# A change to a kernel

A Trainium2 kernel in raw Bass. Each change is traced through the code before it is run; then its result is given, and at the end why.

## The inputs

The reference program's inputs, by name, type and shape:

~~~text
x: float32 [16, 56, 128]
ctx_512: float32 [16, 1500, 64]
L0_xattn_ln1_g: float32 [128]
L0_xattn_ln1_b: float32 [128]
L0_xattn_ln2_g: float32 [128]
L0_xattn_ln2_b: float32 [128]
L0_xattn_a1_wq: float32 [16, 128, 32]
L0_xattn_a1_wk: float32 [16, 128, 32]
L0_xattn_a1_wv: float32 [16, 128, 32]
L0_xattn_a1_li1_w: float32 [512, 128]
L0_xattn_a1_li1_b: float32 [128]
L0_xattn_a1_lnx_g: float32 [128]
L0_xattn_a1_lnx_b: float32 [128]
L0_xattn_a1_lny_g: float32 [128]
L0_xattn_a1_lny_b: float32 [128]
L0_xattn_a1_ln3_g: float32 [128]
L0_xattn_a1_ln3_b: float32 [128]
L0_xattn_a1_li2_w: float32 [128, 512]
L0_xattn_a1_li2_b: float32 [512]
L0_xattn_a1_li3_w: float32 [512, 128]
L0_xattn_a1_li3_b: float32 [128]
L0_xattn_a2_wq: float32 [16, 128, 32]
L0_xattn_a2_wk: float32 [16, 64, 32]
L0_xattn_a2_wv: float32 [16, 64, 32]
L0_xattn_a2_li1_w: float32 [512, 128]
L0_xattn_a2_li1_b: float32 [128]
L0_xattn_a2_lnx_g: float32 [128]
L0_xattn_a2_lnx_b: float32 [128]
L0_xattn_a2_lny_g: float32 [64]
L0_xattn_a2_lny_b: float32 [64]
L0_xattn_a2_ln3_g: float32 [128]
L0_xattn_a2_ln3_b: float32 [128]
L0_xattn_a2_li2_w: float32 [128, 512]
L0_xattn_a2_li2_b: float32 [512]
L0_xattn_a2_li3_w: float32 [512, 128]
L0_xattn_a2_li3_b: float32 [128]
L0_ffn_w_gate: float32 [8, 128]
L0_ffn_W1: float32 [8, 128, 512]
L0_ffn_b1: float32 [8, 512]
L0_ffn_W2: float32 [8, 512, 128]
L0_ffn_b2: float32 [8, 128]
L1_xattn_Wq: float32 [128, 128]
L1_xattn_bq: float32 [128]
L1_xattn_Wk: float32 [64, 128]
L1_xattn_bk: float32 [128]
L1_xattn_Wv: float32 [64, 128]
L1_xattn_bv: float32 [128]
L1_xattn_Wo: float32 [128, 128]
L1_xattn_bo: float32 [128]
L1_ffn_Wg: float32 [128, 8]
L1_ffn_bg: float32 [8]
L1_ffn_W1: float32 [8, 128, 512]
L1_ffn_b1: float32 [8, 512]
L1_ffn_W2: float32 [8, 512, 128]
L1_ffn_b2: float32 [8, 128]
~~~

## The kernel

This version passes the check below. Parts that the changes do not touch are left out, as marked.

~~~python
from contextlib import ExitStack
import concourse.bass as bass
from concourse import mybir
F32 = mybir.dt.float32
F32R = mybir.dt.float32r
ALU = mybir.AluOpType
ACT = mybir.ActivationFunctionType
AX = mybir.AxisListType
NB, SQ, CH = 16, 56, 128
NTOK = NB * SQ
TP = 112
NT = NTOK // TP
CTX_C = 64
NE, HID = 8, 512
NF = HID // 128
EPS = 1e-5
class Kit:
    def __init__(self, nc, ctx):
        self.nc, self.ctx = nc, ctx
        self.shared_sems, self.chains = {}, {}
    def sb(self, name, shape, dt=F32):
        return self.ctx.enter_context(self.nc.sbuf_tensor(name, shape, dt))
    def sem(self, name):
        return self.ctx.enter_context(self.nc.semaphore(name))
    def shared(self, name, adds):
        if name not in self.shared_sems:
            self.shared_sems[name] = [self.sem(name), 0]
        sem, base = self.shared_sems[name]
        self.shared_sems[name][1] += adds
        return sem, base
# ... lines 31 to 34 left out
class Chain:
    def __init__(self, eng, sem, n=0, record=None):
        self.eng, self.sem, self.n, self.record = eng, sem, n, record
    def then(self, ins):
        self.n += 1
        if self.record is not None:
            self.record[1] = self.n
        ins.then_inc(self.sem, 1)
        self.eng.wait_ge(self.sem, self.n)
# ... lines 44 to 47 left out
def layer_norm(nc, K, name, X, XA, outs=(), affine=None, prefetch=None):
# ... lines 49 to 53 left out
    xa_ready, xa0 = K.shared("ln_xa", 4)
# ... lines 55 to 57 left out
    def copy_out(eng, out, half, bank):
        dst, gain, bias = out
        src, d = K.ps[:, bank + half, 0:448], dst[:, 448 * half:448 * half + 448]
# ... lines 61 to 66 left out
    with nc.Block() as block:
# ... lines 68 to 72 left out
        def _(dve):
            for half in range(2):
# ... lines 75 to 83 left out
                nc.vector.tensor_scalar(rstd[0:TP, 0, t], mv[0:TP, t, 1], EPS, None, ALU.add).then_inc(var_ready, 1)
# ... lines 85 to 91 left out
            if affine is not None:
                dst, gain, bias = affine
                for half in range(2):
                    t = slice(HT * half, HT * half + HT)
                    dve.wait_ge(xa_ready, xa0 + 2 * half + 2)
                    nc.vector.tensor_tensor(dst[0:TP, t, :], XA[0:TP, t, :], over_tiles(gain, HT),
                                            ALU.mult).then_inc(gain_done, 1)
# ... lines 99 to 106 left out
        def _(pool):
            for half in range(2):
                t = slice(HT * half, HT * half + HT)
                pool.wait_ge(var_ready, var0 + half + 1)
                nc.gpsimd.tensor_tensor(rstd[0:TP, 1, t], rstd[0:TP, 0, t], K.mhalf12[0:TP, 0:HT],
                                        ALU.pow).then_inc(rstd_ready, 1)
                pool.wait_ge(rstd_ready, rstd0 + half + 1)
        if outs:
            @block.tensor
            def _(pe):
                for o in range(len(outs)):
                    for n in range(NT):
                        if o == 0 and n % 2 == 0:
                            pe.wait_ge(xa_ready, xa0 + n // 2 + 1)
# ... lines 121 to 129 left out
def fold_query_weights(nc, K, name, WQ, WK, nchunk, mask, M, WQT, WKM, bq=None, qbias=None):
# ... lines 131 to 133 left out
    qb_ready = K.sem(f"{name}_qb") if bq is not None else None
    with nc.Block() as block:
        @block.tensor
        def _(pe):
# ... lines 138 to 152 left out
            if bq is not None:
# ... lines 154 to 159 left out
        def _(dve):
            o = K.chain(dve, "fold_chain")
            for c in range(nchunk):
# ... lines 163 to 166 left out
                o.then(nc.vector.tensor_copy(K.wkt[:, :], K.ps[:, 0, 128:192]))
                nc.vector.tensor_tensor(WKM[:, :, :], over_tiles(K.wkt[:, :], nh),
                                        mask.unsqueeze(2).broadcast_to([128, nh, 64]),
                                        ALU.mult).then_inc(wkm_ready, 1)
                dve.wait_ge(wkm_ready, c + 1)
                dve.wait_ge(m_ready, c + 1)
                for b in range(max(1, nh * 64 // 512)):
                    w = min(512, nh * 64)
                    k = w // 64
                    for half in range(2):
                        last = nc.vector.tensor_copy(
                            M[:, nh * c + k * b:nh * c + k * b + k, 64 * half:64 * half + 64],
                            K.ps[:, 1 + b, 0:w].rearrange("p (h c) -> p h c", h=k))
                last.then_inc(m_copied, 1)
# ... lines 181 to 191 stand in the diff
            for W, src in ((WQ, xT), (WK, yT)):
                for c in range(4):
                    for half in range(2):
                        if k >= 8:
                            pe.wait_ge(proj_copied, k - 7)
                        nc.tensor.matmul(K.ps[:, k % 8, 0:448], W[:, 128 * c:128 * c + 128],
                                         src[:, 448 * half:448 * half + 448],
# ... lines 199 to 201 left out
        def _(act):
            for k in range(16):
                dst, c, half = (qT, kT)[k // 8], k % 8 // 2, k % 2
# ... lines 205 to 215 left out
    def wait_from_second(eng, sem, p, value):
        if not isinstance(p, int) or value > 0:
# ... lines 218 to 227 left out
    with nc.Block() as block:
        @block.gpsimd
        def _(pool):
            def emit(p, par, lag, cur):
                if cur:
                    e = E[par][0:120, :, 0:SQ]
                    pool.wait_ge(sum_done, p + 1)
                    nc.gpsimd.tensor_tensor(e, e, over_tiles(K.mask[0:120, :], H), ALU.mult).then_inc(mask_done, 1)
# ... lines 236 to 281 left out
        def _(dve):
# ... lines 283 to 291 left out
            def emit(p, par, lag, cur):
# ... lines 293 to 298 left out
                if lag:
# ... lines 300 to 302 left out
                    nc.vector.tensor_tensor(before, before, SM[0:120, :].unsqueeze(2).broadcast_to([120, H, SQ]),
                                            ALU.mult).then_inc(norm_done, 1)
                if cur:
# ... lines 306 to 308 left out
                    nc.vector.tensor_reduce(mx, sc, axis=AX.X, op=ALU.max).then_inc(mx_done, 1)
                    dve.wait_ge(mx_done, p + 1)
                    wait_from_second(dve, tr_done, p, 2 * p - 2)
                    nc.vector.tensor_tensor(E[par][0:120, :, 0:SQ].rearrange("p (b h) t -> p b h t", b=2), sc,
                                            mx.unsqueeze(3).broadcast_to([120, 2, 8, SQ]),
                                            ALU.subtract).then_inc(sub_done, 1)
                    if not isinstance(p, int) or p + 1 < NT:
                        slices(p + 1)
                if cur:
# ... lines 318 to 320 left out
                    nc.vector.tensor_reduce(SM[0:120, :], E[par][0:120, :, 0:SQ], axis=AX.X,
                                            op=ALU.add).then_inc(sum_done, 1)
                    dve.wait_ge(sum_done, p + 1)
                    nc.vector.reciprocal(SM[0:120, :], SM[0:120, :]).then_inc(rec_done, 1)
# ... lines 325 to 327 left out
        def _(act):
            def emit(p, par, lag, cur):
                if lag:
                    wait_from_second(act, o_done, p, 2 * p - 2)
                    for u in range(2):
                        act.wait_ge(v_done, 2 * p - 1 + u)
                        nc.scalar.copy(VS[0:120, u, :], K.ps[0:120, (6, 2)[u], 0:512]).then_inc(v_copied, 1)
                if cur:
                    act.wait_ge(sub_done, p + 1)
                    nc.scalar.activation(E[par][0:120, :, 0:SQ], E[par][0:120, :, 0:SQ], ACT.Exp,
                                         scale=scale).then_inc(ex_done, 1)
# ... lines 339 to 349 left out
def normalise_attention(nc, K, name, Zall, oT, sel, vbias, zt, rzt, prefetch=None):
# ... lines 351 to 363 left out
    with nc.Block() as block:
# ... lines 365 to 377 left out
        def _(pe):
            pe.wait_ge(rec_done, k0 + 1)
            nc.tensor.transpose(K.ps[0:112, 0, 0:128], Zall[:, :], K.ident[:, :]).then_inc(zt_done, 1)
# ... lines 381 to 391 left out
        def _(dve):
            nc.vector.reciprocal(Zall[:, :], Zall[:, :]).then_inc(rec_done, 1)
# ... lines 394 to 400 left out
            nc.vector.tensor_tensor(RL, rz, RH.bitcast(F32), ALU.subtract).then_inc(rl_done, 1)
            for k in range(2 * nchunk):
# ... lines 403 to 405 left out
                nc.vector.tensor_tensor(oT[:, c, cols], oT[:, c, cols], K.ps[:, 1 + k % 2, 0:448],
                                        ALU.mult).then_inc(bc_used, 1)
                if vbias is not None:
                    dve.wait_ge(bc_used, bc0 + k + 1)
                    nc.vector.tensor_scalar(oT[:, c, cols], oT[:, c, cols], vbias, None, ALU.add)
def project_and_add(nc, K, name, dst, terms, bias, srcT, W):
# ... lines 412 to 414 left out
    with nc.Block() as block:
        @block.gpsimd
        def _(pool):
            o = Chain(pool, base_done, base0)
            o.then(nc.gpsimd.tensor_tensor(dst[0:TP, :, :], terms[0][0:TP, :, :], over_tiles(bias), ALU.add))
            for t in terms[1:]:
                o.then(nc.gpsimd.tensor_tensor(dst[0:TP, :, :], dst[0:TP, :, :], t[0:TP, :, :], ALU.add))
        @block.tensor
        def _(pe):
            for n in range(NT):
                for c in range(nchunk):
                    last = nc.tensor.matmul(K.ps[0:TP, n // 4, 128 * (n % 4):128 * (n % 4) + 128],
                                            srcT[:, c, TP * n:TP * n + TP], W[:, c, :],
# ... lines 428 to 430 left out
        @block.vector
        def _(dve):
            dve.wait_ge(base_done, base0 + len(terms))
            for half in range(2):
# ... lines 435 to 443 stand in the diff
                f, half = k % NF, k // NF
                nc.tensor.matmul(K.ps[:, k, 0:448], W[:, 128 * f:128 * f + 128],
                                 xT[:, 448 * half:448 * half + 448], start=True, stop=True).then_inc(h_done, 1)
        @block.scalar
        def _(act):
            for k in range(2 * NF):
                f, half = k % NF, k // NF
                act.wait_ge(h_done, h0 + k + 1)
                nc.scalar.activation(hT[:, f, 448 * half:448 * half + 448], K.ps[:, k, 0:448], ACT.Gelu,
                                     bias=bias[:, f:f + 1])
class ExpertLoader:
    def __init__(self, nc, W1_dram, W2_dram, Wb1, Wb2, w1_loaded, w2_loaded):
        self.W1, self.W2, self.Wb1, self.Wb2 = W1_dram, W2_dram, Wb1, Wb2
        self.w1_loaded, self.w2_loaded = w1_loaded, w2_loaded
    def first(self, sp, e, u):
        sp.dma_start(self.Wb1[:, u, :], self.W1[bass.ds(e, 1), :, :].rearrange("e c h -> (e c) h")
                     ).then_inc(self.w1_loaded[u], 16)
    def second(self, sp, e, u):
        sp.dma_start(self.Wb2[:, u, :, :], self.W2[bass.ds(e, 1), :, :].rearrange("e (f p) d -> (e p) f d", p=128)
                     ).then_inc(self.w2_loaded[u], 16)
def mixture(nc, K, name, X, xT, gate_w, gate_b, top, b1c, b2, load, Wb1, Wb2, hT, bufs):
    G, G2, EQ, SMALL, CW, CWT = bufs
# ... lines 466 to 473 left out
    XH, XL = K.YH[:, 0, 0:NTOK], K.YH[:, 1, 0:NTOK]
    W1H = K.YL[:, 0, 0:2 * HID].rearrange("p (u h) -> p u h", u=2)
    W1L = K.YL[:, 1, 0:2 * HID].rearrange("p (u h) -> p u h", u=2)
# ... lines 477 to 501 left out
    def dve_token_parts(dve):
        nc.vector.tensor_copy(XH, xT[:, :]).then_inc(xh_done, 1)
        dve.wait_ge(xh_done, k0 + 1)
        nc.vector.tensor_tensor(XL, xT[:, :], XH.bitcast(F32), ALU.subtract)
    def dve_gates(dve):
# ... lines 507 to 523 left out
        nc.vector.tensor_tensor(g, g, bc(0), ALU.subtract).then_inc(sub_done, 1)
# ... lines 525 to 531 left out
        else:
# ... lines 533 to 535 left out
            nc.vector.tensor_tensor(cw, cw, g, ALU.mult).then_inc(cw_done, 1)
# ... lines 537 to 545 left out
    with nc.Block() as block:
# ... lines 547 to 556 left out
        def _(pe):
# ... lines 558 to 568 left out
            def output(t, v):
                u, half = divmod(v, 2)
                pe.wait_ge(g_done, 16 * t + 4 * v + 4)
                if half == 0:
                    pe.wait_ge(load.w2_loaded[u], 16 * t + 16)
# ... lines 574 to 595 left out
        def _(act):
            def turn(t):
                for v in range(UNITS):
# ... lines 599 to 603 left out
                    for f in range(NF):
                        act.wait_ge(h_done, 16 * t + 4 * v + f + 1)
                        nc.scalar.activation(hT[:, v % 2, f, :], K.ps[:, f, 0:448], ACT.Gelu,
                                             bias=B1S[:, u, f:f + 1]).then_inc(g_done, 1)
# ... lines 608 to 613 left out
        def _(dve):
# ... lines 615 to 617 left out
            def columns(t, u):
# ... lines 619 to 624 left out
                dve.wait_ge(load.w1_loaded[u], 16 * t + 16)
                nc.vector.tensor_copy(W1H[:, u, :], Wb1[:, u, :]).then_inc(wh_done, 1)
                dve.wait_ge(wh_done, 2 * t + u + 1)
                nc.vector.tensor_tensor(W1L[:, u, :], Wb1[:, u, :], W1H[:, u, :].bitcast(F32),
                                        ALU.subtract).then_inc(split_done, 1)
            def turn(t, last_turn=False):
                for v in range(UNITS):
# ... lines 632 to 641 left out
                    for i in range(4):
                        n = 4 * half + i
                        last = nc.vector.scalar_tensor_tensor(
                            X[0:TP, n, :], K.ps[0:TP, 4 + v % 2, 128 * i:128 * i + 128],
                            CWS[0:TP, u, n:n + 1], X[0:TP, n, :], ALU.mult, ALU.add)
# ... lines 647 to 656 left out
BLOCKS = 7
# ... lines 658 to 660 left out
TT = 125
NTT = 12
GC = GT * TT
# ... lines 664 to 671 left out
def misc_at(m, lag, nxt):
    if m in (1, 2, 3):
        return ("y", 0, m - 1)
    if m in (8, 9, 10) and nxt:
        return ("y", 1, m - 8)
    if m in Q_STEPS and nxt:
        return ("q", 0, Q_STEPS.index(m))
# ... lines 679 to 698 stand in the diff
    sc_done = sem("sc_done")
    mxp_done, mx_done = sem("mxp_done"), sem("mx_done")
    ex_shared, ex_done = sem("ex_shared"), sem("ex_done")
    tr_done = sem("tr_done")
    cp = [sem(f"cp{g}") for g in range(GROUPS)]
# ... lines 704 to 710 stand in the diff
            emit(p, True, True, True)
        emit(7, True, True, False)
        emit(8, True, False, False)
    def pe_free_t_bank(pe, p, m, g, misc, lag, cur, nxt):
# ... lines 715 to 721 left out
        before = misc_at(m - 1, lag, nxt) if g == 0 and m > 0 and cur else None
# ... lines 723 to 736 left out
    def pe_y_transposes(beta, par, g, bank):
        for j in range(GT):
            last = nc.tensor.transpose(ps[:, bank, TT * j:TT * j + TT], yt[:, par, GT * g + j, :],
                                       ident[0:TT, 0:TT])
        last.then_inc(yT_done, 1)
    def pe_q(p_next, k, bank):
        for h in range(4):
            last = nc.tensor.matmul(ps[:, bank, 112 * h:112 * h + 112], M[:, 4 * k + h, :],
                                    xT[:, bass.ds(112 * p_next, 112)], start=True, stop=True)
        last.then_inc(q_done, 1)
    def pe_o(bank):
        for h in range(16):
            if nchunk == 4:
                j, c, first, final = h % 4, h // 4, True, True
            else:
                j, c, first, final = h // 4, 0, h % 4 == 0, h % 4 == 3
# ... lines 753 to 775 left out
    def pe_pair(pe):
        def emit(p, lag, cur, nxt):
            for m in range(STEPS if cur else BLOCKS):
                par, i = divmod(m, BLOCKS)
                n = 14 * p + m
                for g in range(GROUPS):
# ... lines 782 to 791 left out
                    if g == 2:
                        misc = misc_at(m, lag, nxt)
                        if misc and (cur or misc[0] == "o"):
# ... lines 795 to 797 left out
                            if kind == "y":
                                beta = 2 * p + 1 + mp
                                if with_ln:
                                    pe.wait_ge(yn_done, beta + 1)
                                else:
                                    pe.wait_ge(y_loaded[(1 + mp) % 2], 16 * (beta - (1 + mp) % 2) + 32)
# ... lines 804 to 809 left out
                    if cur:
                        if i == 0 and g == 0:
                            pe.wait_ge(ql_done, 2 * p + par + 1)
                            pe.wait_ge(yl_done, 2 * p + par + 1)
# ... lines 814 to 831 left out
    def copy_group(eng, copy, p, m, g, lag):
        slot = 3 * m + g
        n2 = 14 * p + m - 2
        par, i = divmod((m - 2) % STEPS, BLOCKS)
# ... lines 836 to 840 left out
        copy(PT[0:TT, par, GT * g:GT * g + GT, 128 * i:128 * i + 128],
             ps[0:TT, t_bank(slot), :].rearrange("p (j c) -> p j c", j=GT)).then_inc(cp[g], 1)
    def act_pair(act):
        def emit(p, lag, cur, nxt):
            for m in range(STEPS if cur else BLOCKS):
# ... lines 846 to 849 left out
                if (cur and m >= 1) or (lag and m == 0):
# ... lines 851 to 856 left out
                    nc.scalar.activation(P[:, pm % 2, 2 * GC:3 * GC], ps[:, 2, 0:GC], ACT.Exp,
                                         bias=NM[:, pm:pm + 1], scale=scale,
                                         accum_out=ZP[:, pm, 0:1]).then_inc(ex_shared, 1)
                    b = (pm % 2) * 3
                    nc.scalar.activation(P[:, pm % 2, 0:2 * GC].rearrange("p (a b) -> p a b", a=2),
                                         ps[:, b:b + 2, 0:GC], ACT.Exp, bias=NM[:, pm:pm + 1],
                                         scale=scale, accum_out=ZP[:, pm, 1:2]).then_inc(ex_done, 1)
# ... lines 864 to 866 left out
                if misc and (cur or misc[0] == "o"):
# ... lines 868 to 873 left out
                    elif kind == "o":
                        act.wait_ge(o_done, p)
                        nc.scalar.copy(oT[:, :, bass.ds(112 * (p - 1), 112)],
# ... lines 877 to 886 left out
    def act_y_copy(act, beta, k, bank, first):
        act.wait_ge(yT_done, 3 * beta + k + 1)
        if not first:
            act.wait_ge(yl_done, beta)
        nc.scalar.copy(YF[:, GC * k:GC * k + GC], ps[:, bank, 0:GC]).then_inc(yT_copied, 1)
    def act_q_copy(act, p, k, bank, first):
        act.wait_ge(q_done, 4 * p + k + 1)
        if not first:
# ... lines 895 to 897 left out
    def dve_q_copy(dve, p, k, bank, first):
        dve.wait_ge(q_done, 4 * p + k + 1)
        if not first:
            dve.wait_ge(ql_done, 2 * p)
        nc.vector.tensor_tensor(QF[:, 4 * k:4 * k + 4, :],
                                ps[:, bank, 0:448].rearrange("p (h t) -> p h t", h=4),
                                qbias[:, 4 * k:4 * k + 4].unsqueeze(2).broadcast_to([128, 4, 112]),
                                ALU.add).then_inc(q_copied, 1)
# ... lines 906 to 909 left out
        nc.vector.tensor_copy(Q[:, par, :].rearrange("p (h s) -> p h s", h=16),
                              QF[:, :, 56 * par:56 * par + 56]).then_inc(qh_done, 1)
    def dve_y_high(dve, beta, par, old):
        dve.wait_ge(yT_copied, 3 * beta + 3)
# ... lines 914 to 929 stand in the diff
                par, i = divmod(m, BLOCKS)
                n = 14 * p + m
                if cur and m == 0:
                    dve_q_high(dve, p, 1, lag)
                if nxt and m == 12:
                    dve_q_high(dve, p + 1, 0, True)
                if cur and m == 4:
                    dve_y_high(dve, 2 * p + 1, 1, lag)
# ... lines 938 to 946 stand in the diff
                    b = (m % 2) * 3
                    dve.wait_ge(sc_done, 3 * n + 2)
                    nc.vector.tensor_reduce(MP[:, m, 0:1], ps[:, b:b + 2, 0:GC], axis=AX.XY, op=ALU.max)
                    dve.wait_ge(sc_done, 3 * n + 3)
                    nc.vector.tensor_reduce(MP[:, m, 1:2], ps[:, 2, 0:GC], axis=AX.X,
                                            op=ALU.max).then_inc(mxp_done, 1)
                    dve.wait_ge(mxp_done, n + 1)
                    nc.vector.tensor_scalar(NM[:, m:m + 1], MP[:, m, 0:1], MP[:, m, 1:2], -scale,
                                            ALU.max, ALU.mult).then_inc(mx_done, 1)
                misc = misc_at(m, lag, nxt)
# ... lines 957 to 969 stand in the diff
            o.pool.wait_ge(sc_done, 21 * (beta - 1))
        nc.gpsimd.tensor_tensor(YL[:, par, :], YF[:, :], YH[:, par, :].bitcast(F32),
                                ALU.subtract).then_inc(yl_done, 1)
        o.pool.wait_ge(yl_done, beta + 1)
    def pool_q_low(o, beta, p, par):
        o.pool.wait_ge(qh_done, beta + 1)
        nc.gpsimd.tensor_tensor(Q[64:128, par, :].rearrange("p (h s) -> p h s", h=16),
                                QF[64:128, :, 56 * par:56 * par + 56],
                                Q[64:128, par, :].rearrange("p (h s) -> p h s", h=16).bitcast(F32),
                                ALU.subtract).then_inc(ql_done, 1)
        o.pool.wait_ge(ql_done, beta + 1)
    def pool_yv(o, beta, par, old):
        if with_ln:
            o.pool.wait_ge(yn_done, beta + 1)
        else:
            o.pool.wait_ge(y_loaded[par], 16 * (beta - par) + 32)
        if old:
            o.pool.wait_ge(pv_done, 2 * beta - 2)
        nc.gpsimd.tensor_tensor(yv[:, par, :, :], yt[:, par, :, 0:64], K.zero_bc, ALU.add).then_inc(yv_done, 1)
        o.pool.wait_ge(yv_done, beta + 1)
    def pool_z(o, beta, par):
        o.pool.wait_ge(ex_done, 7 * beta + 7)
# ... lines 992 to 1031 stand in the diff
                    pool_q_low(o, beta + 1, p, 1)
                if cur:
                    pool_yv(o, beta, par, lag)
# ... lines 1035 to 1047 stand in the diff
        @block.sync
        def _(sp):
# ... lines 1050 to 1061 stand in the diff
                    if with_ln:
                        sp.wait_ge(yn_done, k - 1)
                    else:
                        sp.wait_ge(yv_done, k - 1)
                        sp.wait_ge(yT_done, 3 * k - 3)
                    load(k, par)
        @block.tensor
        def _(pe):
# ... lines 1070 to 1073 left out
            if with_ln:
                pe.wait_ge(yn_done, 1)
            else:
                pe.wait_ge(y_loaded[0], 32)
# ... lines 1078 to 1086 left out
        def _(act):
            if qbias is None:
                for k in range(4):
                    act_q_copy(act, 0, k, 5 + k % 2, True)
            for g in range(3):
                act_y_copy(act, 0, g, 5 + g % 2, True)
            for_pairs(act, act_pair(act))
        @block.vector
        def _(dve):
# ... lines 1096 to 1122 stand in the diff
    o.then(nc.gpsimd.memset(t, 1.0))
    o.then(nc.gpsimd.affine_select(t, t, pattern=[[1, width]], compare_op=ALU.is_ge, fill=0.0,
                                   base=0, channel_multiplier=-group))
    o.then(nc.gpsimd.affine_select(t, t, pattern=[[-1, width]], compare_op=ALU.is_ge, fill=0.0,
                                   base=group - 1, channel_multiplier=group))
def group_mask(pool_order, nc, t, heads, group):
    o = pool_order
    o.then(nc.gpsimd.memset(t, 1.0))
    o.then(nc.gpsimd.affine_select(t, t, pattern=[[-group, heads]], compare_op=ALU.is_ge, fill=0.0,
                                   base=0, channel_multiplier=1))
    o.then(nc.gpsimd.affine_select(t, t, pattern=[[group, heads]], compare_op=ALU.is_ge, fill=0.0,
                                   base=group - 1, channel_multiplier=-1))
class Arena:
    def __init__(self, flat):
        self.flat, self.at = flat, 0
# ... lines 1138 to 1152 left out
def build(nc, d, out, K):
    xin = d["x"].rearrange("b s c -> (b s) c")
    yout = out.rearrange("b s c -> (b s) c")
    K.ps = K.ctx.enter_context(nc.psum_tensor("ps", [128, 8, 512], F32))
    arena = K.sb("arena", [128, 2 * NTT * 896])
    K.PT = arena[:, :].rearrange("p (u j c) -> p u j c", u=2, j=NTT)
    K.P = K.sb("P", [128, 2, NTT * TT])
    K.YH, K.YL = K.sb("YH", [128, 2, NTT * TT], F32R), K.sb("YL", [128, 2, NTT * TT], F32R)
    K.YF = K.sb("YF", [128, NTT * TT])
    K.yt = K.sb("yt", [TT, 2, NTT, 128])
    K.yv, K.yraw = K.sb("yv", [TT, 2, NTT, 64]), K.sb("yraw", [TT, 2, NTT, 64])
    K.QF, K.Q = K.sb("QF", [128, 16, TP]), K.sb("Q", [128, 2, 16 * SQ], F32R)
    K.U = K.sb("U", [128, 16, TP])
    K.NM, K.MP, K.ZP = K.sb("NM", [128, STEPS]), K.sb("MP", [128, STEPS, 2]), K.sb("ZP", [128, STEPS, 2])
    K.LNS = K.sb("LNS", [128, 2, 3, NTT])
    K.b1s, K.cws = K.sb("b1s", [128, 2, NF]), K.sb("cws", [TP, 2, NT])
    K.ln_stats, K.ln_mv = K.sb("ln_stats", [TP, NT, 6]), K.sb("ln_mv", [TP, NT, 2])
    K.ln_rstd = K.sb("ln_rstd", [TP, 2, NT])
    X = K.sb("X", [TP, NT, CH])
    xnT = K.sb("xnT", [128, NTOK])
    oT = K.sb("oT", [128, 4, NTOK])
    Zall = K.sb("Zall", [128, BLOCKS * NB])
    M = K.sb("M", [128, 16, 128])
    wv = K.sb("wv", [128, 16, 32])
    qbias = K.sb("qbias", [128, 16])
    K.ident = K.sb("ident", [128, 128])
    K.mhalf12, inv64 = K.sb("mhalf12", [128, NTT]), K.sb("inv64", [TT, NTT])
    eps12, zero = K.sb("eps12", [TT, NTT]), K.sb("zero", [TT, 1])
    K.inv64, K.eps12 = inv64[:, :], eps12[:, :]
    K.zero_bc = zero[:, :].unsqueeze(2).broadcast_to([TT, NTT, CTX_C])
    K.expert_m8 = K.sb("expert_m8", [TP, NT, NE])
    hm0, hm1 = K.sb("hm0", [128, 4]), K.sb("hm1", [128, 16])
    lny = K.sb("lny", [TT, 2, CTX_C])
# ... lines 1186 to 1195 left out
    def col(v):
        a, b = at[v]
        return cols[:, a:b]
    K.z_dram = nc.dram_tensor("z_scratch", [BLOCKS * NB, 128], F32).ap()
    A = Arena(arena)
# ... lines 1201 to 1203 left out
    qT, kT = A.take(4, NTOK + 8), A.take(4, NTOK)
    hT = arena[:, qT_at:qT_at + NF * NTOK].rearrange("p (f t) -> p f t", f=NF)
    a1 = {k: A.take(512) for k in ("wq", "wk", "wv")}
    li1, li2, li3 = A.take(4, CH), A.take(HID), A.take(NF, CH)
    QS, KS, YS, VS = A.take(4, CH), A.take(4, 2, 4 * SQ), A.take(2, CH), A.take(2, 512)
    E, AT, MX, SM = A.take(16, 64), A.take(8, 120), A.take(16), A.take(16)
    E2 = arena[:, NT * CH:NT * CH + 16 * 64].rearrange("p (h s) -> p h s", h=16)
    K.wkt = A.take(CTX_C)
# ... lines 1212 to 1216 left out
    K.mask = mask
    A1, A2 = "L0_xattn_a1_", "L0_xattn_a2_"
    x_loaded, rows_loaded, vecs_loaded = K.sem("x_loaded"), K.sem("rows_loaded"), K.sem("vecs_loaded")
    a1_loaded, a2_loaded = K.sem("a1_loaded"), K.sem("a2_loaded")
    const_step = K.sem("const_step")
    cols_done = K.sem("cols_done")
    def bcast(v, n=TP):
        return v.unsqueeze(0).broadcast_to([n, v.shape[0]])
# ... lines 1225 to 1228 left out
    def load_vectors(sp):
        for v in VECS:
            sp.dma_start(stage[at[v][0]:at[v][1], :], d[v].unsqueeze(0)).then_inc(vecs_loaded, 16)
        for v, n in MATS:
            src = d[v]
            if len(src.shape) == 1:
                src = src.rearrange("(f p) -> f p", p=128)
            elif src.shape[1] == HID:
                src = src.rearrange("e (f p) -> (e f) p", p=128)
            sp.dma_start(stage[at[v][0]:at[v][1], :], src).then_inc(vecs_loaded, 16)
        sp.wait_ge(rows_loaded, 32)
    def load_a1(sp):
        for k in ("wq", "wk", "wv"):
            sp.dma_start(heads_of(a1[k]), by_head(d[A1 + k])).then_inc(a1_loaded, 16)
        sp.dma_start(li1, d[A1 + "li1_w"].rearrange("(c p) o -> p c o", p=128)).then_inc(a1_loaded, 16)
        sp.dma_start(li2, d[A1 + "li2_w"]).then_inc(a1_loaded, 16)
        sp.dma_start(li3, d[A1 + "li3_w"].rearrange("(c p) o -> p c o", p=128)).then_inc(a1_loaded, 16)
        sp.wait_ge(vecs_loaded, 16 * (len(VECS) + len(MATS)))
    def load_a2(sp):
# ... lines 1248 to 1260 stand in the diff
            sp.dma_start(X[:, :, :], row_tiles(xin)).then_inc(x_loaded, 16)
            for k in ("ln1_g", "ln1_b"):
                sp.dma_start(rows[k], bcast(d["L0_xattn_" + k])).then_inc(rows_loaded, 16)
            sp.wait_ge(x_loaded, 16)
        @block.vector
        def _(dve):
            nc.vector.memset(K.mhalf12[:, :], -0.5)
            nc.vector.memset(inv64[:, :], 1.0 / CTX_C)
            nc.vector.memset(eps12[:, :], EPS)
            nc.vector.memset(zero[:, :], 0.0)
            nc.vector.memset(QS, 0.0)
            nc.vector.memset(KS, 0.0)
            nc.vector.memset(YS, 0.0)
            nc.vector.memset(E, 0.0)
            nc.vector.memset(E2, 0.0)
            nc.vector.memset(qT[:, :, NTOK:NTOK + 8], 0.0)
# ... lines 1277 to 1279 left out
        def _(pool):
            o = Chain(pool, const_step)
            o.then(nc.gpsimd.memset(K.ident[:, :], 1.0))
            o.then(nc.gpsimd.affine_select(K.ident[:, :], K.ident[:, :], pattern=[[-1, 128]],
                                           compare_op=ALU.is_equal, fill=0.0, base=0, channel_multiplier=1))
            for t, base in ((mask, 0), (mask_b, 64)):
                o.then(nc.gpsimd.memset(t, 1.0))
                o.then(nc.gpsimd.affine_select(t, t, pattern=[[1, SQ]], compare_op=ALU.is_gt, fill=0.0,
                                               base=base, channel_multiplier=-1))
            o.then(nc.gpsimd.affine_select(mask_b, mask_b, pattern=[[0, SQ]], compare_op=ALU.is_ge, fill=0.0,
                                           base=-64, channel_multiplier=1))
# ... lines 1291 to 1296 stand in the diff
    with nc.Block() as block:
        @block.tensor
        def _(pe):
            nc.tensor.transpose(K.ps[:, 0, 0:ncols], stage[0:ncols, :], K.ident[0:ncols, 0:ncols]
                                ).then_inc(cols_done, 1)
        @block.vector
        def _(dve):
            dve.wait_ge(cols_done, 1)
            nc.vector.tensor_copy(cols[:, :], K.ps[:, 0, 0:ncols])
    layer_norm(nc, K, "ln_xy", X, XA,
# ... lines 1307 to 1323 stand in the diff
    li1, li2, li3 = B.take(4, CH), B.take(HID), B.take(NF, CH)
    li1_b, li3_b = B.take(CH, parts=TP), B.take(CH, parts=TP)
    zt, rzt = B.take(CH), B.take(16, SQ)
    sel = B.take(4, CH)
# ... lines 1328 to 1339 left out
    def load_post(sp):
        for dst, src in ((li1, d[A2 + "li1_w"].rearrange("(c p) o -> p c o", p=128)),
                         (li1_b, bcast(d[A2 + "li1_b"])), (li3_b, bcast(d[A2 + "li3_b"])),
                         (li2, d[A2 + "li2_w"]),
                         (li3, d[A2 + "li3_w"].rearrange("(c p) o -> p c o", p=128)),
                         (XI[0:TP, :, :], row_tiles(xin))):
            sp.dma_start(dst, src).then_inc(post_loaded, 16)
        sp.wait_ge(post_loaded, 96)
    selector("sel0", 4, 32)
    normalise_attention(nc, K, "nrm0", Zall, oT, sel, None, zt, rzt, prefetch=load_post)
    project_and_add(nc, K, "xa0_out", XO, [X], li1_b, oT, li1)
    layer_norm(nc, K, "ln3b", XO, XA, outs=[(xnT, col(A2 + "ln3_g"), col(A2 + "ln3_b"))])
    hidden_layer(nc, K, "ff2", xnT, li2, col(A2 + "li2_b"), hT)
    project_and_add(nc, K, "ff2_out", X, [X, XO, XI], li3_b, hT, li3)
# ... lines 1354 to 1356 left out
    def load_m0(sp):
        sp.dma_start(b2, d["L0_ffn_b2"]).then_inc(m0_small, 16)
        for u in range(2):
            load0.first(sp, u, u)
            load0.second(sp, u, u)
        sp.wait_ge(m0_small, 16)
    layer_norm(nc, K, "ln_m0", X, XA, outs=[(xnT, None, None)], prefetch=load_m0)
    mixture(nc, K, "moe0", X, xnT, col("L0_ffn_w_gate"), None, 2, col("L0_ffn_b1"), b2, load0,
            Wb1, Wb2, hM, moe)
    l1_loaded, wv_zero = K.sem("l1_loaded"), K.sem("wv_zero")
    with nc.Block() as block:
        @block.vector
        def _(dve):
            nc.vector.memset(wv[:, :, :], 0.0).then_inc(wv_zero, 1)
        @block.sync
        def _(sp):
# ... lines 1373 to 1375 left out
            src = d["L1_xattn_Wv"].rearrange("c (a j k) -> c a j k", j=4, k=8)
            dst = wv[:, :, :].rearrange("p (a j) k -> p a j k", j=4)
            for half in range(2):
                for j in range(4):
                    sp.dma_start(dst[64 * half:64 * half + 64, :, j, 8 * j:8 * j + 8], src[:, :, j, :]
                                 ).then_inc(l1_loaded, 16)
    layer_norm(nc, K, "ln_x3", X, XA, outs=[(xnT, None, None)], prefetch=lambda sp: sp.wait_ge(l1_loaded, 160))
# ... lines 1383 to 1389 stand in the diff
        sp.dma_start(li1_b, bcast(d["L1_xattn_bo"])).then_inc(wo_loaded, 16)
        sp.wait_ge(wo_loaded, 32)
    selector("sel1", 1, 8)
    normalise_attention(nc, K, "nrm1", Zall, oT1, sel, col("L1_xattn_bv"), zt, rzt, prefetch=load_wo)
    project_and_add(nc, K, "xa1_out", X, [X], li1_b, oT1, Wo)
# ... lines 1395 to 1397 left out
    def load_m1(sp):
        sp.dma_start(b2, d["L1_ffn_b2"]).then_inc(m1_small, 16)
        sp.dma_start(gw, d["L1_ffn_Wg"]).then_inc(m1_small, 16)
        sp.dma_start(bg, bcast(d["L1_ffn_bg"])).then_inc(m1_small, 16)
        for u in range(2):
            load1.first(sp, u, u)
            load1.second(sp, u, u)
        sp.wait_ge(m1_small, small0 + 48)
    layer_norm(nc, K, "ln_m1", X, XA, outs=[(xnT, None, None)], prefetch=load_m1)
    mixture(nc, K, "moe1", X, xnT, gw, bg, 1, col("L1_ffn_b1"), b2, load1, Wb1, Wb2, hM, moe)
    out_stored = K.sem("out_stored")
    with nc.Block() as block:
        @block.sync
        def _(sp):
            sp.dma_start(row_tiles(yout), X[:, :, :]).then_inc(out_stored, 16)
# ... lines 1413 to 1428 left out
~~~

## The check

Each version is built for the chip and then run in the instruction-level simulator with its race detector on. The run must end, and the outputs must be finite and agree with the reference within bounds. A version can fail by a data race, a semaphore race, a deadlock, NaN or inf, wrong values, a read of memory that it has not written, or a refusal by the build. The simulator fills memory that was never written with NaN and refuses most reads of bytes that still belong to an earlier tile.

## Change 1, to the kernel above

~~~diff
--- before.py
+++ after.py
@@ -181,11 +181,14 @@
             if bq is not None:
                 dve.wait_ge(qb_ready, 1)
                 nc.vector.tensor_copy(qbias[:, :], K.ps[:, 3, 0:16])
-def self_attention(nc, K, xT, yT, qT, kT, WQ, WK, WV, oT, bufs, scale):
+def self_attention(nc, K, xT, yT, qT, kT, WQ, WK, WV, oT, bufs, scale, beside):
     QS, KS, YS, VS, E, AT, MX, SM = bufs
     H, D = 16, 32
     proj_done, proj_copied = K.sem("sa_proj"), K.sem("sa_projc")
     with nc.Block() as block:
+        block.vector(beside[0])
+        block.gpsimd(beside[1])
+        block.sync(beside[2])
         @block.tensor
         def _(pe):
             k = 0
@@ -435,9 +438,13 @@
                 dve.wait_ge(mm_done, mm0 + half + 1)
                 nc.vector.tensor_tensor(dst[0:TP, 4 * half:4 * half + 4, :], dst[0:TP, 4 * half:4 * half + 4, :],
                                         K.ps[0:TP, half, :].rearrange("p (n c) -> p n c", n=4), ALU.add)
-def hidden_layer(nc, K, name, xT, W, bias, hT):
+def hidden_layer(nc, K, name, xT, W, bias, hT, beside=None):
     h_done, h0 = K.shared("hidden_h", 2 * NF)
     with nc.Block() as block:
+        if beside is not None:
+            block.vector(beside[0])
+            block.gpsimd(beside[1])
+            block.sync(beside[2])
         @block.tensor
         def _(pe):
             for k in range(2 * NF):
@@ -679,20 +686,94 @@
     if m == O_STEP and lag:
         return ("o", 0, 0)
     return None
-def cross_attention(nc, K, name, ctx_dram, xT, M, qbias, scale, wv, oT, Zall, with_ln,
-                    g_bc=None, b_bc=None):
+LN_STEPS = 5
+class PoolOrder:
+    def __init__(self, pool, step, base):
+        self.pool, self.step, self.base, self.k = pool, step, base, 0
+    def then(self, ins):
+        ins.then_inc(self.step, 1)
+        self.k += 1
+        self.pool.wait_ge(self.step, self.base + self.k)
+class ContextNorm:
+    def __init__(self, nc, K, name, ctx_dram, g_bc, b_bc):
+        self.nc, self.K, self.g_bc, self.b_bc = nc, K, g_bc, b_bc
+        self.LNS, self.yt, self.yraw = K.LNS, K.yt, K.yraw
+        self.ctx_v = ctx_dram.rearrange("b (r j) c -> b r j c", j=NTT)
+        self.y_loaded = [K.sem(f"{name}_y_loaded0"), K.sem(f"{name}_y_loaded1")]
+        self.y_sum1, self.y_sum2 = K.sem(f"{name}_y_sum1"), K.sem(f"{name}_y_sum2")
+        self.y_cent, self.y_sq = K.sem(f"{name}_y_cent"), K.sem(f"{name}_y_sq")
+        self.yn_done = K.sem(f"{name}_yn_done")
+        self.pool_step = K.sem(f"{name}_pool_step")
+        self.yT_done = None
+    def load(self, sp, k, par):
+        src = self.ctx_v[bass.ds(k, 1), :, :, :].rearrange("b r j c -> (b r) j c")
+        sp.dma_start(self.yraw[:, par, :, :], src).then_inc(self.y_loaded[par], 16)
+    def first(self, beta):
+        def dve_part(dve):
+            self.dve_y_sum1(dve, beta, beta)
+            self.dve_y_sum2(dve, beta, beta)
+        def pool_part(pool):
+            o = PoolOrder(pool, self.pool_step, LN_STEPS * beta)
+            self.pool_ln1(o, beta, beta)
+            self.pool_ln2(o, beta, beta)
+        def sp_part(sp):
+            self.load(sp, beta, beta)
+        return dve_part, pool_part, sp_part
+    def dve_y_sum1(self, dve, beta, par):
+        dve.wait_ge(self.y_loaded[par], 8 * (beta - par) + 16)
+        if not (isinstance(beta, int) and beta < 2):
+            dve.wait_ge(self.yn_done, beta - 1)
+        self.nc.vector.tensor_reduce(self.LNS[0:TT, par, 0, :], self.yraw[:, par, :, :], axis=AX.X,
+                                op=ALU.add).then_inc(self.y_sum1, 1)
+    def dve_y_sum2(self, dve, beta, par):
+        dve.wait_ge(self.y_sq, beta + 1)
+        self.nc.vector.tensor_reduce(self.LNS[0:TT, par, 1, :], self.yt[:, par, :, 0:64], axis=AX.X,
+                                op=ALU.add).then_inc(self.y_sum2, 1)
+    def pool_ln1(self, o, beta, par):
+        o.pool.wait_ge(self.y_sum1, beta + 1)
+        ymean = self.LNS[0:TT, par, 0, :]
+        o.then(self.nc.gpsimd.tensor_tensor(self.LNS[0:TT, par, 2, :], ymean, self.K.inv64, ALU.mult))
+        self.nc.gpsimd.tensor_tensor(self.yraw[:, par, :, :], self.yraw[:, par, :, :],
+                                self.LNS[0:TT, par, 2, :].unsqueeze(2).broadcast_to([TT, NTT, 64]),
+                                ALU.subtract).then_inc(self.y_cent, 1)
+        o.pool.wait_ge(self.y_cent, beta + 1)
+        if self.yT_done is not None:
+            o.pool.wait_ge(self.yT_done, 3 * (beta - 2) + 3)
+        self.nc.gpsimd.tensor_tensor(self.yt[:, par, :, 0:64], self.yraw[:, par, :, :], self.yraw[:, par, :, :],
+                                ALU.mult).then_inc(self.y_sq, 1)
+        o.pool.wait_ge(self.y_sq, beta + 1)
+    def pool_ln2(self, o, beta, par):
+        o.pool.wait_ge(self.y_sum2, beta + 1)
+        o.then(self.nc.gpsimd.tensor_tensor(self.LNS[0:TT, par, 1, :], self.LNS[0:TT, par, 1, :], self.K.inv64, ALU.mult))
+        o.then(self.nc.gpsimd.tensor_tensor(self.LNS[0:TT, par, 1, :], self.LNS[0:TT, par, 1, :], self.K.eps12, ALU.add))
+        o.then(self.nc.gpsimd.tensor_tensor(self.LNS[0:TT, par, 1, :], self.LNS[0:TT, par, 1, :], self.K.mhalf12[0:TT, :], ALU.pow))
+        o.then(self.nc.gpsimd.tensor_tensor(self.yraw[:, par, :, :], self.yraw[:, par, :, :],
+                                       self.LNS[0:TT, par, 1, :].unsqueeze(2).broadcast_to([TT, NTT, 64]),
+                                       ALU.mult))
+        o.then(self.nc.gpsimd.tensor_tensor(self.yraw[:, par, :, :], self.yraw[:, par, :, :],
+                                       self.g_bc.unsqueeze(1).broadcast_to([TT, NTT, 64]), ALU.mult))
+        o.then(self.nc.gpsimd.tensor_tensor(self.yt[:, par, :, 0:64], self.yraw[:, par, :, :],
+                                       self.b_bc.unsqueeze(1).broadcast_to([TT, NTT, 64]), ALU.add))
+        self.nc.gpsimd.tensor_tensor(self.yt[:, par, :, 64:128], self.yraw[:, par, :, :],
+                                self.b_bc.unsqueeze(1).broadcast_to([TT, NTT, 64]),
+                                ALU.add).then_inc(self.yn_done, 1)
+        o.pool.wait_ge(self.yn_done, beta + 1)
+def cross_attention(nc, K, name, ctx_dram, xT, M, qbias, scale, wv, oT, Zall, norm):
     nchunk = oT.shape[1]
     ps, ident = K.ps, K.ident
     PT, P, YH, YL, YF, yt, yv, yraw = K.PT, K.P, K.YH, K.YL, K.YF, K.yt, K.yv, K.yraw
     QF, Q, U, NM, MP, ZP = K.QF, K.Q, K.U, K.NM, K.MP, K.ZP
-    LNS = K.LNS
     def sem(s):
         return K.sem(f"{name}_{s}")
-    y_loaded = [sem("y_loaded0"), sem("y_loaded1")]
-    y_sum1, y_cent, y_sq, y_sum2 = sem("y_sum1"), sem("y_cent"), sem("y_sq"), sem("y_sum2")
-    yn_done = sem("yn_done")
+    with_ln = norm is not None
+    if with_ln:
+        y_loaded, yn_done = norm.y_loaded, norm.yn_done
+    else:
+        y_loaded = [sem("y_loaded0"), sem("y_loaded1")]
     yv_done = sem("yv_done")
     yT_done, yT_copied = sem("yT_done"), sem("yT_copied")
+    if with_ln:
+        norm.yT_done = yT_done
     yh_done, yl_done = sem("yh_done"), sem("yl_done")
     q_done, q_copied = sem("q_done"), sem("q_copied")
     qh_done, ql_done = sem("qh_done"), sem("ql_done")
@@ -704,7 +785,6 @@
     pv_done, u_done = sem("pv_done"), sem("u_done")
     o_done, o_copied = sem("o_done"), sem("o_copied")
     z_done = sem("z_done")
-    pool_step = sem("pool_step")
     def for_pairs(eng, emit):
         emit(0, False, True, True)
         with eng.Fori(1, 7) as p:
@@ -914,16 +994,6 @@
         if old:
             dve.wait_ge(sc_done, 21 * (beta - 1))
         nc.vector.tensor_copy(YH[:, par, :], YF[:, :]).then_inc(yh_done, 1)
-    def dve_y_sum1(dve, beta, par):
-        dve.wait_ge(y_loaded[par], 8 * (beta - par) + 16)
-        if not (isinstance(beta, int) and beta < 2):
-            dve.wait_ge(yn_done, beta - 1)
-        nc.vector.tensor_reduce(LNS[0:TT, par, 0, :], yraw[:, par, :, :], axis=AX.X,
-                                op=ALU.add).then_inc(y_sum1, 1)
-    def dve_y_sum2(dve, beta, par):
-        dve.wait_ge(y_sq, beta + 1)
-        nc.vector.tensor_reduce(LNS[0:TT, par, 1, :], yt[:, par, :, 0:64], axis=AX.X,
-                                op=ALU.add).then_inc(y_sum2, 1)
     def dve_pair(dve):
         def emit(p, lag, cur, nxt):
             for m in range(STEPS if cur else BLOCKS):
@@ -938,9 +1008,9 @@
                 if nxt and m == 11:
                     dve_y_high(dve, 2 * p + 2, 0, True)
                 if with_ln and nxt and i == 1:
-                    dve_y_sum1(dve, 2 * p + par + 2, par)
+                    norm.dve_y_sum1(dve, 2 * p + par + 2, par)
                 if with_ln and nxt and i == 3:
-                    dve_y_sum2(dve, 2 * p + par + 2, par)
+                    norm.dve_y_sum2(dve, 2 * p + par + 2, par)
                 if (lag and m < 2) or (cur and m >= 2):
                     copy_group(dve, nc.vector.tensor_copy, p, m, 1, lag)
                 if cur:
@@ -957,13 +1027,6 @@
                 if misc and cur and misc[0] == "q" and qbias is not None:
                     dve_q_copy(dve, p + 1, misc[2], t_bank(3 * m + 3), False)
         return emit
-    class PoolOrder:
-        def __init__(self, pool, base):
-            self.pool, self.base, self.k = pool, base, 0
-        def then(self, ins, more=None):
-            ins.then_inc(pool_step, 1)
-            self.k += 1
-            self.pool.wait_ge(pool_step, self.base + self.k)
     def pool_y_low(o, beta, par, old):
         o.pool.wait_ge(yh_done, beta + 1)
         if old:
@@ -992,40 +1055,10 @@
         nc.gpsimd.tensor_tensor(Zall[:, bass.ds(7 * beta, 7)], ZP[:, 7 * par:7 * par + 7, 0],
                                 ZP[:, 7 * par:7 * par + 7, 1], ALU.add).then_inc(z_done, 1)
         o.pool.wait_ge(z_done, beta + 1)
-    def pool_ln1(o, beta, par):
-        o.pool.wait_ge(y_sum1, beta + 1)
-        ymean = LNS[0:TT, par, 0, :]
-        o.then(nc.gpsimd.tensor_tensor(LNS[0:TT, par, 2, :], ymean, K.inv64, ALU.mult))
-        nc.gpsimd.tensor_tensor(yraw[:, par, :, :], yraw[:, par, :, :],
-                                LNS[0:TT, par, 2, :].unsqueeze(2).broadcast_to([TT, NTT, 64]),
-                                ALU.subtract).then_inc(y_cent, 1)
-        o.pool.wait_ge(y_cent, beta + 1)
-        if not (isinstance(beta, int) and beta < 2):
-            o.pool.wait_ge(yT_done, 3 * (beta - 2) + 3)
-        nc.gpsimd.tensor_tensor(yt[:, par, :, 0:64], yraw[:, par, :, :], yraw[:, par, :, :],
-                                ALU.mult).then_inc(y_sq, 1)
-        o.pool.wait_ge(y_sq, beta + 1)
-    def pool_ln2(o, beta, par):
-        o.pool.wait_ge(y_sum2, beta + 1)
-        o.then(nc.gpsimd.tensor_tensor(LNS[0:TT, par, 1, :], LNS[0:TT, par, 1, :], K.inv64, ALU.mult))
-        o.then(nc.gpsimd.tensor_tensor(LNS[0:TT, par, 1, :], LNS[0:TT, par, 1, :], K.eps12, ALU.add))
-        o.then(nc.gpsimd.tensor_tensor(LNS[0:TT, par, 1, :], LNS[0:TT, par, 1, :], K.mhalf12[0:TT, :], ALU.pow))
-        o.then(nc.gpsimd.tensor_tensor(yraw[:, par, :, :], yraw[:, par, :, :],
-                                       LNS[0:TT, par, 1, :].unsqueeze(2).broadcast_to([TT, NTT, 64]),
-                                       ALU.mult))
-        o.then(nc.gpsimd.tensor_tensor(yraw[:, par, :, :], yraw[:, par, :, :],
-                                       g_bc.unsqueeze(1).broadcast_to([TT, NTT, 64]), ALU.mult))
-        o.then(nc.gpsimd.tensor_tensor(yt[:, par, :, 0:64], yraw[:, par, :, :],
-                                       b_bc.unsqueeze(1).broadcast_to([TT, NTT, 64]), ALU.add))
-        nc.gpsimd.tensor_tensor(yt[:, par, :, 64:128], yraw[:, par, :, :],
-                                b_bc.unsqueeze(1).broadcast_to([TT, NTT, 64]),
-                                ALU.add).then_inc(yn_done, 1)
-        o.pool.wait_ge(yn_done, beta + 1)
-    LN_STEPS = 7
     PRE = 2 * LN_STEPS if with_ln else 0
     def pool_pair(pool):
         def emit(p, lag, cur, nxt):
-            o = PoolOrder(pool, PRE + 2 * LN_STEPS * p)
+            o = PoolOrder(pool, norm.pool_step if with_ln else None, PRE + 2 * LN_STEPS * p)
             for par in range(2 if cur else 1):
                 beta = 2 * p + par
                 if cur and par == 0:
@@ -1035,13 +1068,13 @@
                 if par == 1 or lag:
                     pool_z(o, beta - 1, (par + 1) % 2)
                 if with_ln and nxt:
-                    pool_ln1(o, beta + 2, par)
+                    norm.pool_ln1(o, beta + 2, par)
                 if (par == 0 and cur) or nxt:
                     pool_y_low(o, beta + 1, (par + 1) % 2, lag or par == 1)
                 if par == 1 and nxt:
                     pool_q_low(o, beta + 1, p + 1, 0)
                 if with_ln and nxt:
-                    pool_ln2(o, beta + 2, par)
+                    norm.pool_ln2(o, beta + 2, par)
         return emit
     ctx_v = ctx_dram.rearrange("b (r j) c -> b r j c", j=NTT)
     with nc.Block() as block:
@@ -1050,12 +1083,13 @@
             def load(k, par):
                 src = ctx_v[bass.ds(k, 1), :, :, :].rearrange("b r j c -> (b r) j c")
                 if with_ln:
-                    sp.dma_start(yraw[:, par, :, :], src).then_inc(y_loaded[par], 16)
+                    norm.load(sp, k, par)
                 else:
                     for half in range(2):
                         sp.dma_start(yt[:, par, :, 64 * half:64 * half + 64], src).then_inc(y_loaded[par], 16)
-            load(0, 0)
-            load(1, 1)
+            if not with_ln:
+                load(0, 0)
+                load(1, 1)
             with sp.Fori(0, 7) as p:
                 for par in range(2):
                     k = 2 * p + 2 + par
@@ -1096,27 +1130,15 @@
             if qbias is not None:
                 for k in range(4):
                     dve_q_copy(dve, 0, k, 5 + k % 2, True)
-            if with_ln:
-                dve_y_sum1(dve, 0, 0)
-                dve_y_sum1(dve, 1, 1)
             dve_q_high(dve, 0, 0, False)
-            if with_ln:
-                dve_y_sum2(dve, 0, 0)
             dve_y_high(dve, 0, 0, False)
-            if with_ln:
-                dve_y_sum2(dve, 1, 1)
+            dve.wait_ge(yh_done, 1)
+            nc.vector.tensor_tensor(YL[:, 0, :], YF[:, :], YH[:, 0, :].bitcast(F32),
+                                    ALU.subtract).then_inc(yl_done, 1)
             for_pairs(dve, dve_pair(dve))
         @block.gpsimd
         def _(pool):
-            o = PoolOrder(pool, 0)
-            if with_ln:
-                pool_ln1(o, 0, 0)
-                pool_ln2(o, 0, 0)
-            pool_q_low(o, 0, 0, 0)
-            pool_y_low(o, 0, 0, False)
-            if with_ln:
-                pool_ln1(o, 1, 1)
-                pool_ln2(o, 1, 1)
+            pool_q_low(PoolOrder(pool, None, 0), 0, 0, 0)
             for_pairs(pool, pool_pair(pool))
 def block_selector(pool_order, nc, t, width, group):
     o = pool_order
@@ -1248,13 +1270,13 @@
         for k in ("ln2_g", "ln2_b", "a1_li1_b", "a1_li3_b"):
             sp.dma_start(rows[k], bcast(d["L0_xattn_" + k])).then_inc(rows_loaded, 16)
         for i, k in enumerate(("g", "b")):
-            sp.dma_start(lny[:, i, :], bcast(d[A2 + "lny_" + k], TT)).then_inc(a2_loaded, 16)
+            sp.dma_start(lny[:, i, :], bcast(d[A2 + "lny_" + k], TT)).then_inc(rows_loaded, 16)
         sp.dma_start(heads_of(WQ2), by_head(d[A2 + "wq"])).then_inc(a2_loaded, 16)
         sp.dma_start(heads_of(WK2, 64), by_head(d[A2 + "wk"])).then_inc(a2_loaded, 16)
         for half in range(2):
             sp.dma_start(wv[64 * half:64 * half + 64, :, :], by_head(d[A2 + "wv"])).then_inc(a2_loaded, 16)
         sp.wait_ge(a1_loaded, 96)
-        sp.wait_ge(rows_loaded, 96)
+        sp.wait_ge(rows_loaded, 128)
     with nc.Block() as block:
         @block.sync
         def _(sp):
@@ -1291,6 +1313,7 @@
             o.then(nc.gpsimd.tensor_tensor(mask, mask, mask_b, ALU.add))
             group_mask(o, nc, hm0[:, :], 4, 32)
             group_mask(o, nc, hm1[:, :], 16, 8)
+    norm = ContextNorm(nc, K, "xa0", d["ctx_512"], lny[:, 0, :], lny[:, 1, :])
     layer_norm(nc, K, "ln_in", X, XA, prefetch=load_vectors)
     layer_norm(nc, K, "ln1", XA, XA, affine=(X, rows["ln1_g"], rows["ln1_b"]),
                prefetch=load_a1)
@@ -1307,17 +1330,16 @@
                outs=[(xnT, col(A1 + "lnx_g"), col(A1 + "lnx_b")), (ynT, col(A1 + "lny_g"), col(A1 + "lny_b"))],
                prefetch=load_a2)
     self_attention(nc, K, xnT, ynT, qT, kT, a1["wq"], a1["wk"], a1["wv"], oT,
-                   (QS, KS, YS, VS, (E, E2), AT, MX, SM), 32 ** -0.5)
+                   (QS, KS, YS, VS, (E, E2), AT, MX, SM), 32 ** -0.5, beside=norm.first(0))
     project_and_add(nc, K, "sa_out", XO, [X], rows["a1_li1_b"], oT, li1)
     layer_norm(nc, K, "ln3a", XO, XA, outs=[(xnT, col(A1 + "ln3_g"), col(A1 + "ln3_b"))])
-    hidden_layer(nc, K, "ff1", xnT, li2, col(A1 + "li2_b"), hT)
+    hidden_layer(nc, K, "ff1", xnT, li2, col(A1 + "li2_b"), hT, beside=norm.first(1))
     project_and_add(nc, K, "ff1_out", X, [X, XO], rows["a1_li3_b"], hT, li3)
     layer_norm(nc, K, "ln2", X, XA, affine=(X, rows["ln2_g"], rows["ln2_b"]))
     layer_norm(nc, K, "ln_x2", X, XA, outs=[(xnT, col(A2 + "lnx_g"), col(A2 + "lnx_b"))],
-               prefetch=lambda sp: sp.wait_ge(a2_loaded, 96))
+               prefetch=lambda sp: sp.wait_ge(a2_loaded, 64))
     fold_query_weights(nc, K, "fold0", WQ2, WK2, 4, hm0[:, :], M, WQT, WKM)
-    cross_attention(nc, K, "xa0", d["ctx_512"], xnT, M, None, 32 ** -0.5, wv, oT, Zall, True,
-                    g_bc=lny[:, 0, :], b_bc=lny[:, 1, :])
+    cross_attention(nc, K, "xa0", d["ctx_512"], xnT, M, None, 32 ** -0.5, wv, oT, Zall, norm)
     B = Arena(arena)
     XA, XO, XI = B.take(NT, CH), B.take(NT, CH), B.take(NT, CH)
     hT = B.take(NF, NTOK)
@@ -1383,7 +1405,7 @@
     K.wkt = wkt1
     fold_query_weights(nc, K, "fold1", WQ1, WK1, 1, hm1[:, :], M, WQT1, WKM1, bq=col("L1_xattn_bq"), qbias=qbias)
     oT1 = oT[:, 0:1, :]
-    cross_attention(nc, K, "xa1", d["ctx_512"], xnT, M, qbias, 8 ** -0.5, wv, oT1, Zall, False)
+    cross_attention(nc, K, "xa1", d["ctx_512"], xnT, M, qbias, 8 ** -0.5, wv, oT1, Zall, None)
     wo_loaded = K.sem("wo_loaded")
     def load_wo(sp):
         sp.dma_start(Wo[:, 0, :], d["L1_xattn_Wo"]).then_inc(wo_loaded, 16)
~~~

### Trace

1. Hunks in diff order.
- `self_attention` takes `beside` and registers its three parts on vector, gpsimd and sync.
- `hidden_layer` does the same optionally.
- New `LN_STEPS = 5`, `PoolOrder` and `ContextNorm`, holding y_loaded, y_sum1, y_sum2, y_cent, y_sq, yn_done and pool_step over yraw, yt and LNS.
- `cross_attention` takes `norm`, drops its own norm helpers and its `pool_step`, and sets `norm.yT_done`.
- The pair emitters call the `norm.` methods. `PoolOrder` gets `norm.pool_step` or None, with base `PRE + 2 * LN_STEPS * p`.
- The sync part no longer issues loads 0 and 1 when `with_ln`.
- The DVE preamble loses sum1/sum2 and gains the first YL subtraction. The pool preamble keeps only `pool_q_low`.
- The lny loads move to rows_loaded (wait 128), and a2_loaded is waited at 64.
- `norm` is built before `ln_in`. `first(0)` goes beside self-attention and `first(1)` beside ff1.

2. Load counts. rows_loaded gets 2 DMAs at the start, 4 rows and 2 lny rows in `load_a2`: 8 * 16 = 128, the new wait. a2_loaded gets wq, wk and two wv halves: 4 * 16 = 64, the new wait. lny is complete inside the block of `ln_xy`, before `first(0)` reads `g_bc`.

3. `first(0)` by hand. SP loads yraw slot 0 and y_loaded[0] reaches 16. DVE waits 8*0+16 = 16, skips the yn_done wait since beta is int 0, and reduces to LNS slot 0. Pool waits y_sum1 >= 1. inv64, eps12 and mhalf12 were set in the first block. yraw, yt and LNS are separate tensors from the arena that self-attention uses. Does DVE wait on something behind it? `dve_y_sum2` waits y_sq >= 1, and Pool produces that after y_sum1 and y_cent; no cycle. The order of two functions registered on one engine of a block is builder behaviour not printed; either order serves these parts.

4. Steps on pool_step, counted from the new methods. `pool_ln1` has one `o.then` (the mean times inv64). The subtract and the square use y_cent and y_sq. `pool_ln2` has six: times inv64, plus eps12, pow, yraw times rstd, yraw times gain, and the yt add. The last add uses yn_done. The total is 1 + 6 = 7 per beta. The removed code had the same seven calls with `LN_STEPS = 7`; the new constant is 5.

5. Does the 5 matter for beta 0? Base is 0, the waits are 1, 2, ..., 7, each equal to the count after its own increment. Exact. pool_step ends at 7.

6. beta 1, in the block of ff1. `PoolOrder(pool, self.pool_step, LN_STEPS * beta)` gives base 5. The first `o.then` is the mult that writes `LNS[0:TT, 1, 2, :]`. It increments 7 to 8 on completion, but the wait is `wait_ge(pool_step, 5 + 1)`. The value is already 7, so the wait passes before the mult has completed. The next instruction is the subtract:
`self.LNS[0:TT, par, 2, :].unsqueeze(2).broadcast_to([TT, NTT, 64])`,
a read of exactly those bytes. Between the two stands only that wait; y_cent comes after the subtract.

7. Could another line order them? The y_sum1 wait precedes the mult. No DVE or SP action sits between. Is Pool program order enough? The GPSIMD page of the Trainium skill says completion gates only what waits on the semaphore and does not hold back the next Pool instruction; it measures stale reads where the reader touches partitions of a different core. Here both use partitions 0 to 124, so each core rereads its own share, and the page does not promise stale bytes on silicon for that. It does not make the increment observed either. Every dependent Pool instruction printed, in this class and in `layer_norm` (`pool.wait_ge(rstd_ready, ...)` after the pow), carries a completion wait. A race detector that orders accesses by semaphores sees a write and a read with none between them.

8. `pool_ln2` for beta 1: o.k = 1. The first then has increment 9 and wait 7; the plus-eps step reads and writes LNS[1,1] at once; its increment is 10 and its wait is 8. The pow has increment 11, wait 9. Each wait is two behind, so each of these read-after-writes is satisfied by an increment two steps older. The yraw multiplies and the yt add are loose the same way.

9. Inside cross-attention, PRE = 10. Pair 0 starts at base 10 with pool_step at 14, so its first wait is 11 against a needed 15; the lag is 4. For p = 1 the base is 20 against 28, and at p = 6 it is 70 against 98. The slack only grows. No wait exceeds the count, so no deadlock comes of it.

10. Removed loads: `first(0)` and `first(1)` gave y_loaded[0] = y_loaded[1] = 16. The loop then loads k = 2 and waits yn_done >= 1, already 2. DVE for beta 2 waits 8*2+16 = 32. Matches.

11. yT_done: None during both `first` calls, as the old skip for beta < 2. In the pair, beta 2 waits 3, the three transposes of context 0. Closed by `pe_y_transposes` incrementing once per group.

12. First YL now on DVE. It waits yh_done >= 1 and reads YF and YH slot 0; f32r is viewed as fp32, legal as elsewhere. yl_done is incremented by DVE once, then by Pool. Can Pool's increment come first? Pool waits yh_done >= 2; that comes after yT_copied for context 1, whose copies wait `yl_done >= beta`, here 1. So DVE's increment precedes. The wait for 2 is exact.

13. xa1: `norm` None, PRE 0, step semaphore None. `then` is never called by `pool_q_low`, `pool_y_low`, `pool_yv` or `pool_z` as far as printed, so None is harmless.

14. Weighing. The counted mismatch, seven increments against a stride of five, is certain on every schedule and is first met in ff1's block at the beta 1 mult and subtract. The stale-satisfied waits all belong to one engine's own increments in sequence, so the fault is an unordered access to LNS rather than an ambiguous semaphore. Values may well come out right, but the detector is expected to report a data race there.

Verdict before the run: it fails with a data race (chance of passing: 4 in 100).

### Result

The version failed with a data race.

~~~text
RaceCondition: Single-core race (core 0)
READ(LNS) without proper synchronization with prior op WRITE(LNS) which is Pool instruction #47, but this READ is only synchronized with Pool instructions through #46.
Prior Instruction I-1530 :  PL TensorTensor wait:S[xa0_y_sum1]>=2 out=[dt.float32@LNS_set+60:[[72, 125], [1, 12]]] in=[dt.float32@LNS_set+36:[[72, 125], [1, 12]], dt.float32@inv64_set:[[12, 125], [1, 12]]] op=AluOpType.mult  update:S[xa0_pool_step]++1
Current Instruction I-1532 :  PL TensorTensor wait:S[xa0_pool_step]>=6 out=[dt.float32@yraw_set+768:[[1536, 125], [1, 768]]] in=[dt.float32@yraw_set+768:[[1536, 125], [1, 768]], dt.float32@LNS_set+60:[[72, 125], [1, 12], [0, 64]]] op=AluOpType.subtract  update:S[xa0_y_cent]++1
~~~

## Trying a fix

Step 6 found it: I-1530, waiting on xa0_y_sum1>=2, is beta 1's mean multiply, and I-1532's xa0_pool_step>=6 comes from base 5. Changing `LN_STEPS` to 7 makes that wait 8 and also mends `PRE` and the pair bases of step 9.

~~~diff
--- before.py
+++ after.py
@@ -687,5 +687,5 @@
         return ("o", 0, 0)
     return None
-LN_STEPS = 5
+LN_STEPS = 7
 class PoolOrder:
     def __init__(self, pool, step, base):
~~~

With stride 7, beta 1 starts at base 7 and ends at 14, which equals `PRE`; pair 0 then takes 14 to 28 and each later pair 14 more, so every wait equals the count after its own increment. No wait exceeds what is produced. The remaining risk is a second fault in the cross-attention blocks, such as the first YL subtraction moved to DVE, though its `yl_done` order holds on the printed lines. Chance of passing: 93 in 100.

The patched version passed the check.

By the count, with `LN_STEPS = 7` every counted wait on `xa0_pool_step` asks for its own increment; the run confirms that the race is gone and that nothing behind the first fault fails the simulator's check. The try's "each later pair 14 more" holds for pairs 1 to 6 only: pairs 7 and 8 are emitted with `nxt` False and take no norm steps. It shows nothing of a chip, on which the patched version was not run. The patch cures the fault and gives up nothing: both contexts' norms stay beside self-attention and ff1, and `PRE` and the pair bases follow the same constant.

## Why change 1 failed

A counted wait orders an access after its producer only if the increments that it counts include the producer's own or one made after the producer completed; this comes from the code and the message. Before the change the constant equalled the steps per context, and one `PoolOrder` from base 0 counted through both first contexts.

For the chip, the GPSIMD page of the Trainium skill places the hazard where a different Q7 core wrote the partitions. Both instructions here start at partition 0, so each core rereads its own share and that hazard does not arise. The fault is shown by the simulator's race detector alone; no chip run is printed.

The trace in hindsight. The verdict was right, and steps 4 and 6 decided it.

Step 11 is false in "the three transposes of context 0": there are three increments of yT_done, each after a group of GT transposes, and the groups together cover the NTT = 12 of the context. The wait for 3 is still right.

Step 3 left the order of parts within a block to unprinted builder behaviour. The patched version bears out, for the simulator, what the trace found of the moved loads, the lny counts and the first YL subtraction.

To carry over. When the base of a counted semaphore chain is computed from a constant, count the increments per call and compare them with that constant at the second call, since the first has base 0 and hides the error.
